# A change to a kernel

A Trainium2 kernel in Tile for eight cores. Each change is traced through the code before it is run; then its result is given, and at the end why.

## The inputs

From the reference program:

~~~python
kernel_name = 'mk_vit_tower_cls_d1_tok_img256_r4_b2dc70'
~~~

The reference program's inputs, by name, type and shape, before any split over the cores:

~~~text
x: bfloat16 [128, 3, 224, 224]
cls_tok: bfloat16 [1, 1, 64]
L0_tok_W: bfloat16 [64, 768]
L0_tok_b: bfloat16 [64]
L0_attn_Wq: bfloat16 [64, 64]
L0_attn_Wk: bfloat16 [64, 64]
L0_ffn_gamma: bfloat16 [64]
L0_ffn_beta: bfloat16 [64]
L0_ffn_Wr: bfloat16 [64, 8]
L0_ffn_br: bfloat16 [8]
L0_ffn_W1: bfloat16 [8, 64, 128]
L0_ffn_b1: bfloat16 [8, 128]
L0_ffn_W2: bfloat16 [8, 128, 64]
L0_ffn_b2: bfloat16 [8, 64]
~~~

## The kernel

This version passes the check below.

~~~python
import random
import numpy as np
import ml_dtypes
import concourse.bass as bass
import concourse.tile as tile
from concourse import mybir
from concourse.libnrt import logical_to_physical_core_id, PhysicalAddress
from concourse.replica_groups import get_dma_mask_from_physical
BF = mybir.dt.bfloat16
F32 = mybir.dt.float32
F32R = mybir.dt.float32r
ACT = mybir.ActivationFunctionType
OP = mybir.AluOpType
AX = mybir.AxisListType
NB = 16
TRIES = 200
SEED_A = 0
SEED_B = 0
N = 197
T = 8 * N
EPS = 1e-5
def input_shard_spec():
    return {"x": (("core_a", "core_b", "hbm"), None, None, None)}
class Op:
    def __init__(self, eng, dur, fn, deps=(), alloc=None, free=None, pri=0, rel=0.0):
        self.eng, self.dur, self.fn, self.deps = eng, dur, fn, [d for d in deps if d is not None]
        self.alloc, self.free = alloc or {}, free or {}
        self.pri, self.rel = pri, rel
        self.t0 = self.end = None
def list_schedule(ops, banks, start, seed):
    rng = random.Random(seed)
    amp = rng.choice((0.0, 0.3, 0.7, 1.2, 2.0)) if seed else 0.0
    grain = rng.choice((0.1, 0.15, 0.3)) if seed else 0.15
    for op in ops:
        op.t0 = op.end = None
        op.p2 = op.pri + amp * rng.gauss(0, 1)
        op.ids = {}
        op.nd = len(op.deps)
    succ = {}
    for op in ops:
        for d in op.deps:
            succ.setdefault(id(d), []).append(op)
    eng = {}
    idle = {k: [(start, i) for i in range(n)] for k, n in banks.items()}
    held = {}
    ready = [(i, op) for i, op in enumerate(ops) if op.nd == 0]
    idx = {id(op): i for i, op in enumerate(ops)}
    rdy = {id(op): op.rel for op in ops}
    left = len(ops)
    while left:
        best = None
        for i, op in ready:
            t = max(rdy[id(op)], eng.get(op.eng, start))
            ok = True
            for k, n in op.alloc.items():
                if n > len(idle[k]):
                    ok = False
                    break
                t = max(t, sorted(idle[k])[n - 1][0] + 0.1)
            if not ok:
                continue
            key = (int(t / grain), op.p2, i)
            if best is None or key < best[0]:
                best = (key, t, i, op)
        if best is None:
            return None
        _, t, i, op = best
        op.t0, op.end = t, t + op.dur
        eng[op.eng] = op.end
        for k, n in op.alloc.items():
            idle[k].sort()
            op.ids[k] = [b_[1] for b_ in idle[k][:n]]
            del idle[k][:n]
        for k, bs in op.free.items():
            for src, j in bs:
                idle[k].append((op.end, src.ids[k][j]))
        ready.remove((i, op))
        for o2 in succ.get(id(op), ()):
            lat = (0.22 if op.eng == "P" else 0.12) if o2.eng != op.eng else 0.0 if op.eng == "P" else 0.13
            rdy[id(o2)] = max(rdy[id(o2)], op.end + lat)
            o2.nd -= 1
            if o2.nd == 0:
                ready.append((idx[id(o2)], o2))
        left -= 1
    return max(o.end for o in ops)
def _consts():
    c = np.zeros((128, 780), np.float32)
    eye = np.eye(128, dtype=np.float32)
    c[:, 0:128] = eye
    blk = np.zeros((128, 128), np.float32)
    blk[0:64, 0:64] = 1.0 / 64
    blk[64:, 64:] = 1.0 / 64
    c[:, 128:256] = eye - blk
    c[:, 256:384] = blk
    c[0:64, 384:448] = np.eye(64)
    c[64:, 448:512] = np.eye(64)
    for h in range(2):
        for s in range(4):
            for e in range(8):
                c[h * 32 + s * 8 + e, 708 + h * 4 + s] = 1.0
                c[e, 516 + h * 32 + s * 8 + e] = 1.0
    c[:, 580:708] = 1.0
    return c.astype(ml_dtypes.bfloat16)
def kernel(tc, ins, outs):
    nc = tc.nc
    with nc.allow_low_precision("bf16 intermediates"):
        _kernel(tc, ins, outs)
def _kernel(tc, ins, outs):
    nc = tc.nc
    x = ins["x"]
    out = outs[0]
    PE, V, S, G, SP = nc.tensor, nc.vector, nc.scalar, nc.gpsimd, nc.sync
    ctab = nc.inline_tensor(_consts(), name="ctab")
    from contextlib import ExitStack
    st = ExitStack()
    with st:
        cp = st.enter_context(tc.sbuf_pool(name="cp", bufs=1))
        sa = ExitStack()
        xp = sa.enter_context(tc.sbuf_pool(name="xp", bufs=2))
        wk = sa.enter_context(tc.sbuf_pool(name="wk", bufs=4))
        pm = sa.enter_context(tc.psum_pool(name="pm", bufs=1))
        Z0 = cp.tile([128, 448], BF, name="Z0")
        V.memset(Z0[:].bitcast(F32), 0.0)
        Wm = cp.tile([128, 256], BF, name="Wm")
        S.activation(Wm[:], Z0[:, 0:256], ACT.Copy, bias=0.5)
        cur = [None, 0]
        pools = {"m": pm}
        def bank(dt=F32, n=512, pk="m"):
            op = cur[0]
            if op is None:
                i = cur[1] % 8
                cur[1] += 1
            else:
                i = op.ids[pk][op.k.get(pk, 0)]
                op.k[pk] = op.k.get(pk, 0) + 1
            return pools[pk].tile([128, n], dt, name=f"{pk}{i}")
        def keep_warm(k, t_):
            for _ in range(k):
                PE.matmul(t_[:, 0:256], Wm[:, 0:128], Wm[:, 0:256], start=True, stop=True)
        ET = mybir.EngineType
        sa.enter_context(tc.manual_schedule(engines={ET.PE, ET.Activation, ET.DVE, ET.Pool, ET.SP}))
        S.preload_act_table_set("natural_log_exp_and_others")
        Wn = cp.tile([64, 4, 1024], BF, name="Wn")
        C = cp.tile([128, 780], BF, name="C")
        SP.dma_start(Wn[:, 0, 0:768], ins["L0_tok_W"][:, :])
        S.dma_start(C[:], ctab[:, :])
        I = C[:, 0:128]
        Cblk = C[:, 128:256]
        Oblk = C[:, 256:384]
        Isel = [C[:, 384:448], C[:, 448:512]]
        gam = cp.tile([128, 1], BF, name="gam")
        bet = cp.tile([64, 1], BF, name="bet")
        Wqk = cp.tile([64, 2, 64], BF, name="Wqk")
        W1r = cp.tile([128, 8, 128], BF, name="W1r")
        W2 = cp.tile([128, 8, 64], BF, name="W2")
        Wrr = cp.tile([128, 8], BF, name="Wrr")
        b1r = cp.tile([8, 128], BF, name="b1r")
        b2r = cp.tile([8, 64], BF, name="b2r")
        BmA = cp.tile([72, 320], BF, name="BmA")
        brr = cp.tile([1, 8], BF, name="brr")
        brow = cp.tile([1, 2, 2, 64], BF, name="brow")
        xo = [[xp.tile([128, 14, 2, 14, 16], BF, name=f"x{col}") for col in range(2)] for o in range(2)]
        def zero(t_, eng):
            dst = t_[:].rearrange("p a b c d -> p a (b c d)")
            if eng is V:
                V.tensor_copy(dst, Z0[:].unsqueeze(1).to_broadcast([128, 14, 448]))
            else:
                S.activation(dst.bitcast(F32), Z0[:].bitcast(F32).unsqueeze(1).to_broadcast([128, 14, 224]), ACT.Copy)
        def load(o):
            n = 0
            for rp in range(2):
                for col in range(2):
                    for r in (2 * rp, 2 * rp + 1):
                        img = 4 * o + r + 8 * col
                        for c in range(3):
                            eng = G if n % 4 == 3 else SP
                            n += 1
                            eng.dma_start(
                                xo[o][col][32 * r + 8 * c:32 * r + 8 * c + 8].rearrange("p a b c d -> p a (b c d)"),
                                x[img, c].rearrange("(ny ph pl) w -> ph ny (pl w)", ph=8, pl=2),
                            )
        AT = cp.tile([128, 128], BF, name="AT")
        zero(xo[0][0], V)
        zero(xo[0][1], V)
        V.memset(AT[:], 0.0)
        S.activation(Wn[:, :, 768:1024].bitcast(F32), Z0[0:64, 0:256].bitcast(F32).unsqueeze(1).to_broadcast([64, 4, 128]),
                     ACT.Copy)
        brow = cp.tile([1, 2, 2, 64], BF, name="brow")
        G.dma_start(brow[:, 0], ins["L0_tok_b"][:].unsqueeze(0).unsqueeze(0).to_broadcast([1, 2, 64]))
        G.dma_start(brow[:, 1], ins["cls_tok"][0].unsqueeze(0).to_broadcast([1, 2, 64]))
        G.dma_start(Wqk[:, 0, :], ins["L0_attn_Wq"][:, :])
        G.dma_start(Wqk[:, 1, :], ins["L0_attn_Wk"][:, :])
        load(0)
        wtile = bank()
        keep_warm(13, wtile)
        S.copy(Wn[:, 1, 0:768], Wn[:, 0, 0:768])
        S.copy(Wn[:, 2, 0:768], Wn[:, 0, 0:768])
        V.tensor_copy(Wn[:, 3, 0:768], Wn[:, 0, 0:768])
        WT = cp.tile([128, 32, 64], BF, name="WT")
        Wv = Wn[:].rearrange("e r (cp q) -> e q (r cp)", q=32)
        for k in range(4):
            wtp = bank()
            for i in range(8):
                PE.matmul(wtp[:, 64 * i:64 * i + 64], Wv[:, 8 * k + i, :], C[0:64, 0:64], start=True, stop=True)
            dst = WT[:, 8 * k:8 * k + 8, :].rearrange("p a b -> p (a b)")
            if k % 2:
                S.copy(dst, wtp[:])
            else:
                V.tensor_copy(dst, wtp[:])
        keep_warm(9, wtile)
        bps = bank()
        for i in range(2):
            PE.matmul(bps[:, i:i + 1], brow[:, i].rearrange("o r e -> o (r e)"), C[0:1, 580:581], start=True, stop=True,
                      skip_group_check=True)
        biasf = cp.tile([128, 1], F32, name="biasf")
        V.tensor_copy(biasf[:], bps[:, 0:1])
        cls = cp.tile([128, 1], F32, name="cls")
        V.tensor_copy(cls[:], bps[:, 1:2])
        atp = bank()
        for h in range(2):
            sl = slice(64 * h, 64 * h + 64)
            PE.matmul(atp[sl, 0:64], Wqk[:, 1, :], Wqk[:, 0, :], start=True, stop=True)
            V.tensor_scalar(AT[sl, sl], atp[sl, 0:64], 0.125, None, OP.mult)
        acp = bank()
        PE.matmul(acp[:, 0:128], Cblk, AT[:], start=True, stop=True)
        ACR = cp.tile([128, 128], F32R, name="ACR")
        V.tensor_copy(ACR[:], acp[:, 0:128])
        zero(xo[1][0], S)
        zero(xo[1][1], S)
        load(1)
        for h in range(2):
            sl = slice(64 * h, 64 * h + 64)
            SP.dma_start(gam[sl, :], ins["L0_ffn_gamma"][:].unsqueeze(1))
            SP.dma_start(W1r[sl, :, :], ins["L0_ffn_W1"].rearrange("e d h -> d e h"))
            G.dma_start(Wrr[sl, :], ins["L0_ffn_Wr"][:, :])
        SP.dma_start(bet[:], ins["L0_ffn_beta"][:].unsqueeze(1))
        SP.dma_start(W2[:], ins["L0_ffn_W2"].rearrange("e h d -> h e d"))
        G.dma_start(b1r[:], ins["L0_ffn_b1"][:, :])
        G.dma_start(b2r[:], ins["L0_ffn_b2"][:, :])
        G.memset(BmA[:].bitcast(F32), 0.0)
        G.dma_start(BmA[64:72, 256:320], ins["L0_ffn_b2"][:, :])
        G.dma_start(brr[:], ins["L0_ffn_br"][:].unsqueeze(0))
        eps1 = cp.tile([128, 1], F32, name="eps1")
        eps2 = cp.tile([128, 1], F32, name="eps2")
        V.memset(eps1[:], EPS)
        V.memset(eps2[:], EPS * EPS)
        WrP = cp.tile([128, 128], F32R, name="WrP")
        V.memset(WrP[:].bitcast(F32), 0.0)
        xhrT = cp.tile([128, T + 64], F32R, name="xhrT")
        V.memset(xhrT[:, T:T + 64].bitcast(F32), 0.0)
        CblkR = cp.tile([128, 128], F32R, name="CblkR")
        V.tensor_copy(CblkR[:], Cblk)
        hTs = []
        for q in range(4):
            hT = cp.tile([128, 2, N], F32R, name=f"hT{q}")
            V.tensor_copy(hT[:, :, 0:1], cls[:].unsqueeze(1).to_broadcast([128, 2, 1]))
            hTs.append(hT)
        xhT = cp.tile([128, T], BF, name="xhT")
        h2T = cp.tile([128, T], BF, name="h2T")
        ops = []
        def add(eng, dur, fn, deps=(), alloc=0, free=0, pri=0, rel=0.0):
            if not isinstance(alloc, dict):
                alloc = {"m": alloc} if alloc else {}
            if not isinstance(free, dict):
                free = {"m": [free] if isinstance(free, tuple) else list(free)} if free else {}
            op = Op(eng, dur, fn, deps, alloc, free, pri, rel)
            ops.append(op)
            return op
        SL = 4
        def patch(qs, rel, pri):
            st_ = {}
            last = first = None
            for t0 in range(0, 32, SL):
                def f(t0=t0):
                    if t0 == 0:
                        for q in qs:
                            for g in range(2):
                                st_[q, g] = bank()
                        if len(qs) == 1:
                            st_["w"] = bank()
                    for t in range(t0, t0 + SL):
                        if len(qs) == 1 and t % 2 == 0:
                            for k in range(2):
                                r = 2 * (1 - qs[0] % 2) + k
                                PE.matmul(
                                    st_["w"][64 * k:64 * k + 64, 0:392], Wm[32 * r:32 * r + 32, 0:64],
                                    Z0[32 * r:32 * r + 32, 0:392], start=True, stop=True,
                                    tile_position=(32 * r, 64 * k), skip_group_check=True,
                                )
                        for col in range(2):
                            for q in qs:
                                o, rp = divmod(q, 2)
                                for g in range(2):
                                    r = 2 * rp + g
                                    PE.matmul(
                                        st_[q, g][64 * col:64 * col + 64, 0:196],
                                        WT[32 * r:32 * r + 32, t, :],
                                        xo[o][col][32 * r:32 * r + 32, :, t // 16, :, t % 16],
                                        start=(t == 0), stop=(t == 31),
                                        tile_position=(32 * r, 64 * col),
                                    )
                last = add("P", 0.163 * SL + 0.1, f, [last], alloc=(3 if len(qs) == 1 else 4) if t0 == 0 else 0,
                           free=(first, 2) if len(qs) == 1 and t0 == 28 else 0, pri=pri, rel=rel)
                first = first or last
            return last, st_, {(q, g): (first, 2 * i + g) for i, q in enumerate(qs) for g in range(2)}
        def unit(q, gs, pt_, pri):
            dep, epb, epf = pt_
            ng = len(gs)
            W = N * ng
            g0 = gs[0]
            f = ng / 2.0
            hT = hTs[q]
            hTf = hT[:, g0:g0 + ng].rearrange("p a b -> p (a b)")
            D = {}
            def A(*a, **k):
                return add(*a, pri=pri, **k)
            ev = []
            for i, g in enumerate(gs):
                if i == 0:
                    ev.append(A("A", 0.31, lambda g=g: S.activation(
                        hT[:, g, 1:N], epb[q, g][:, 0:196], ACT.Identity, bias=biasf[:]), [dep], free=epf[q, g]))
                else:
                    ev.append(A("D", 0.33, lambda g=g: V.tensor_scalar(
                        hT[:, g, 1:N], epb[q, g][:, 0:196], biasf[:], None, OP.add), [dep], free=epf[q, g]))
            def layernorm(tag, srcs, deps, eps, scale, dst):
                def fC():
                    D[tag + "c"] = bank()
                    ss = srcs()
                    for i, s_ in enumerate(ss):
                        PE.matmul(D[tag + "c"][:, 0:W], CblkR[:], s_, start=(i == 0), stop=(i == len(ss) - 1))
                oC = A("P", 0.05 + (0.7 if tag == "b" else 0.35) * f, fC, deps, alloc=1)
                def fS():
                    D[tag + "q"] = wk.tile([128, 394], BF, name="sq")
                    S.activation(D[tag + "q"][:, 0:W], D[tag + "c"][:, 0:W], ACT.Square)
                oS = A("A", 0.05 + 0.33 * f, fS, [oC], free=(oC, 0))
                def fO():
                    D[tag + "v"] = bank()
                    PE.matmul(D[tag + "v"][:, 0:W], Oblk, D[tag + "q"][:, 0:W], start=True, stop=True)
                oO = A("P", 0.05 + 0.33 * f, fO, [oS], alloc=1)
                def fL():
                    D[tag + "l"] = wk.tile([128, 394], F32, name="lv")
                    S.activation(D[tag + "l"][:, 0:W], D[tag + "v"][:, 0:W], ACT.Ln, bias=eps[:], scale=scale)
                oL = A("A", 0.14 + 0.33 * f, fL, [oO], free=(oO, 0))
                def fE():
                    D[tag + "r"] = wk.tile([128, 394], F32, name="rs")
                    S.activation(D[tag + "r"][:, 0:W], D[tag + "l"][:, 0:W], ACT.Exp, scale=-0.5)
                oE = A("A", 0.1 + 0.33 * f, fE, [oL])
                oE.dur += 0.1
                oC2 = A("P", 0.05 + (0.7 if tag == "b" else 0.35) * f, fC, [oL], alloc=1)
                D[tag + "oE"] = oE
                return A("D", 0.06 + 0.42 * f, lambda: V.tensor_tensor(
                    dst(), D[tag + "c"][:, 0:W], D[tag + "r"][:, 0:W], OP.mult), [oE, oC2], free=(oC2, 0))
            def xn_dst():
                D["xnT"] = wk.tile([128, 2, N], BF, name="xnT")
                return D["xnT"][:, 0:ng].rearrange("p a b -> p (a b)")
            def fG():
                D["gp"] = bank()
                PE.matmul(D["gp"][:, 0:W], ACR[:], hTf, start=True, stop=True)
            oX = layernorm("a", lambda: [hTf], ev, eps1, 1.0, xn_dst)
            oG = A("P", 0.33 * f, fG, [D["aoE"].deps[0]], alloc=1)
            def fgT():
                D["gT"] = wk.tile([128, 2, N], BF, name="gT")
                V.tensor_tensor(D["gT"][:, 0:ng].rearrange("p a b -> p (a b)"), D["gp"][:, 0:W], D["ar"][:, 0:W], OP.mult)
            ogT = A("D", 0.06 + 0.42 * f, fgT, [oG, oX], free=(oG, 0))
            def fT():
                D["tp"] = bank(BF, 1024)
                for g in range(ng):
                    for b in range(2):
                        PE.transpose(D["tp"][0:99, 256 * g + 128 * b:256 * g + 128 * b + 128],
                                     D["xnT"][:, g, 98 * b:98 * b + 99], I)
            oT = A("P", 0.44 * f, fT, [oX], alloc=1)
            def fxn():
                D["xn"] = wk.tile([128, 2, 2, 128], BF, name="xn")
                V.tensor_copy(D["xn"][0:99, 0:ng].rearrange("p a b c -> p (a b c)"), D["tp"][0:99, 0:256 * ng])
            oEx = []
            oR = []
            for g in range(ng):
                def fS(g=g):
                    sps = [bank() for h in range(2)]
                    D["s", g] = sps
                    for b in range(2):
                        for h in range(2):
                            sl = slice(64 * h, 64 * h + 64)
                            PE.matmul(sps[h][0:99, b * N:(b + 1) * N], D["xnT"][sl, g, 98 * b:98 * b + 99],
                                      D["gT"][sl, g, :], start=True, stop=True)
                oS = A("P", 0.45, fS, [ogT] + ([oR[0][0]] if g else []), alloc=2)
                rr = []
                for h in range(2):
                    def fR(g=g, h=h):
                        nm = wk.tile([128, 2], BF, name="nm", bufs=16)
                        V.tensor_reduce(nm[0:99], D["s", g][h][0:99, 0:394].rearrange("p (b n) -> p b n", b=2), AX.X,
                                        OP.max, negate=True)
                        D["n", g, h] = nm
                    rr.append(A("D", 0.48, fR, [oS], free=(oS, h)))
                oR.append(rr)
            oxn = A("D", 0.05 + 0.28 * f, fxn, [oT], free=(oT, 0))
            for g in range(ng):
                def fST(g=g):
                    stp = [bank() for h in range(2)]
                    D["t", g] = stp
                    for b in range(2):
                        for h in range(2):
                            sl = slice(64 * h, 64 * h + 64)
                            PE.matmul(stp[h][0:99, b * N:(b + 1) * N], D["gT"][sl, g, 98 * b:98 * b + 99],
                                      D["xnT"][sl, g, :], start=(b == 0), stop=False, skip_group_check=True)
                oST0 = A("P", 0.45, fST, [oR[g][0]], alloc=2)
                for h in range(2):
                    def fN(g=g, h=h):
                        for b in range(2):
                            PE.matmul(D["t", g][h][0:99, b * N:b * N + 98],
                                      D["n", g, h][0:98, 0:1].to_broadcast([98, 99]),
                                      C[0:98, 0:98], start=False, stop=False, skip_group_check=True)
                            PE.matmul(D["t", g][h][0:99, b * N + 98:(b + 1) * N],
                                      D["n", g, h][0:99, 1:2].to_broadcast([99, 99]),
                                      C[0:99, 0:99], start=False, stop=True, skip_group_check=True)
                    oN = A("P", 0.4, fN, [oST0, oR[g][h]])
                    def fX(g=g, h=h):
                        pt = wk.tile([128, 2, N], BF, name="pt", bufs=16)
                        S.activation(pt[0:99].rearrange("p b n -> p (b n)"), D["t", g][h][0:99, 0:394], ACT.Exp)
                        D["p", g, h] = pt
                    oEx.append(A("A", 0.38, fX, [oN], free=(oST0, h)))
            def fDA(g):
                if g == 0:
                    D["dn"] = bank()
                    D["av"] = bank()
                for dst, lhs in ((D["dn"], None), (D["av"], D["xn"])):
                    for b, k in ((0, 98), (1, 99)):
                        for h in range(2):
                            sl = slice(64 * h, 64 * h + 64)
                            PE.matmul(dst[sl, g * N:(g + 1) * N],
                                      C[0:k, 580:644] if lhs is None else lhs[0:k, g, b, sl], D["p", g, h][0:k, b, :],
                                      start=(b == 0), stop=(b == 1), skip_group_check=True)
            oDA = []
            for g in range(ng):
                oDA.append(A("P", 0.8, lambda g=g: fDA(g), oEx + [oxn] + oDA, alloc=2 if g == 0 else 0))
            def fLd():
                D["ld"] = wk.tile([128, 394], F32, name="lv")
                S.activation(D["ld"][:, 0:W], D["dn"][:, 0:W], ACT.Ln)
            oLd = A("A", 0.05 + 0.33 * f, fLd, oDA, free=(oDA[0], 0))
            def fRd():
                D["rd"] = wk.tile([128, 394], F32, name="rs")
                S.activation(D["rd"][:, 0:W], D["ld"][:, 0:W], ACT.Exp, scale=-1.0)
            oRd = A("A", 0.2 + 0.33 * f, fRd, [oLd])
            def fU():
                D["u"] = wk.tile([128, 394], F32R, name="u")
                V.tensor_tensor(D["u"][:, 0:W], D["av"][:, 0:W], D["rd"][:, 0:W], OP.mult)
            oU = A("D", 0.06 + 0.42 * f, fU, [oRd], free=(oDA[0], 1))
            lo = 394 * q + N * g0
            cs = slice(lo, lo + W)
            oX2 = layernorm("b", lambda: [hTf, D["u"][:, 0:W]], [oU], eps2, 1.0 + EPS, lambda: xhrT[:, cs])
            A("G", 0.4 + 0.4 * f, lambda: G.tensor_copy(xhT[:, cs], xhrT[:, cs].bitcast(F32)), [oX2])
            A("G", 0.4 + 0.8 * f, lambda: G.tensor_tensor(
                h2T[:, cs], D["u"][:, 0:W].bitcast(F32), hTf.bitcast(F32), OP.add), [oU])
            return oX2
        W1g = cp.tile([128, 8, 128], BF, name="W1g")
        W1p = cp.tile([128, 2, 8, 128], BF, name="W1p")
        b1p = cp.tile([128, 8], F32, name="b1p")
        gamf = cp.tile([128, 1], F32, name="gamf")
        brb = cp.tile([128, 8], F32, name="brb")
        Bm = cp.tile([64, 8, 64], BF, name="Bm")
        def f_w1g():
            V.tensor_copy(gamf[:], gam[:])
            V.tensor_scalar(W1g[:], W1r[:], gamf[:], None, OP.mult)
            for h in range(2):
                sl = slice(64 * h, 64 * h + 64)
                V.tensor_scalar(WrP[sl, 8 * h:8 * h + 8], Wrr[sl, :], gamf[sl, :], None, OP.mult)
        fps = {}
        def f_fold_pe():
            fp = fps[0] = bank()
            for e in range(8):
                PE.matmul(fp[:, e:e + 1], W1r[0:64, e, :], bet[:], start=(e == 0), stop=False, skip_group_check=True)
            PE.matmul(fp[:, 0:8], b1r[:], C[0:8, 0:8], start=False, stop=True, skip_group_check=True)
            fp2 = fps[1] = fp[:, 16:24]
            PE.matmul(fp2[:, 0:8], bet[:].to_broadcast([64, 128]), Wrr[0:64, :], start=True, stop=False)
            PE.matmul(fp2[:, 0:8], C[0:1, 580:708], brr[:], start=False, stop=True)
            fp3 = fps[2] = fp[:, 64:128]
            PE.matmul(fp3[0:64, 0:64], C[0:8, 516:580], b2r[:], start=True, stop=True)
        def f_fold_dve():
            V.tensor_copy(b1p[:], fps[0][:, 0:8])
            V.tensor_copy(brb[:], fps[1][:, 0:8])
            b2rep = cp.tile([64, 64], BF, name="b2rep")
            V.tensor_copy(b2rep[:], fps[2][0:64, 0:64])
            V.tensor_tensor(
                Bm[:], C[0:64, 708:716].unsqueeze(2).to_broadcast([64, 8, 64]),
                b2rep[:].unsqueeze(1).to_broadcast([64, 8, 64]), OP.mult,
            )
            V.tensor_copy(BmA[0:32, 0:256], Bm[0:32, 0:4].rearrange("p s d -> p (s d)"))
        ws = {}
        wTs = {}
        A0, B0, LO = 1024, 1280, T - 64
        HB = 1320
        HL = HB - 64
        def router(g, pk, deps, pri, use_tanh, rel=0.0):
            nI = 13 if g == 2 else 8
            nT = 72 if g == 2 else 64
            D = {}
            def tl(nm, shp=(8,)):
                return cp.tile([128, 13] + list(shp), F32, name=nm, bufs=1)[:, 0:nI]
            def bc(a_):
                return a_.unsqueeze(2).to_broadcast([128, nI, 8])
            def f_pe():
                lp = D["lp"] = bank(pk=pk)
                lpv = lp[:, 0:128].rearrange("p (s e) -> p s e", e=16)
                if g < 2:
                    sts = [xhrT[:, 512 * g + s_:512 * g + 512:4] for s_ in range(4)]
                else:
                    sts = [xhrT[:, A0 + s_:A0 + 256:2] for s_ in range(2)]
                    sts += [xhrT[:, B0 - 216 + s_:B0 + 296:4] for s_ in range(4)]
                    sts += [xhrT[:, c0:c0 + 128] for c0 in (LO, LO - 64)]
                for i, st in enumerate(sts):
                    PE.matmul(lpv[:, i, :], st, WrP[:, 0:16], start=True, stop=True)
            o1 = add("P", 2.3 if g == 2 else 1.1, f_pe, deps, alloc={pk: 1}, pri=pri, rel=rel)
            seq = [o1]
            def d(dur, fn, free=0, deps=()):
                seq.append(add("D", dur, fn, [seq[-1]] + list(deps), free={pk: [(o1, 0)]} if free else 0, pri=pri))
                return seq[-1]
            L = tl(f"L{g}")
            m1, m2, dd, th, w2 = (tl(f"{n_}{g}", ()) for n_ in ("m1", "m2", "dd", "th", "w2"))
            e1, e2, L2, df = (tl(f"{n_}{g}") for n_ in ("e1", "e2", "L2", "df"))
            w = cp.tile([128, 9, 8], F32, name=f"wful{g}")
            wb = cp.tile([128, 72], BF, name=f"wb{g}")
            ws[g] = w
            def f_l():
                lpv = D["lp"][:, 0:128].rearrange("p (s e) -> p s e", e=16)
                k = 0
                for a_, n_ in ((0, 4),) if g < 2 else ((0, 2), (2, 4)):
                    V.tensor_tensor(
                        L[:, k:k + 2 * n_].rearrange("p (h s) e -> p h s e", h=2),
                        lpv[:, a_:a_ + n_, :].rearrange("p s (h e) -> p h s e", h=2),
                        brb[:].unsqueeze(1).unsqueeze(1).to_broadcast([128, 2, n_, 8]), OP.add)
                    k += 2 * n_
                if g == 2:
                    for h in range(2):
                        sl = slice(64 * h, 64 * h + 64)
                        V.tensor_tensor(L[sl, 12], lpv[sl, 6 + h, 8 * h:8 * h + 8], brb[sl, :], OP.add)
            d(0.4 if g == 2 else 0.16, f_l, free=1)
            d(0.26, lambda: V.tensor_reduce(m1, L, AX.X, OP.max))
            d(0.26, lambda: V.tensor_tensor(e1, L, bc(m1), OP.is_equal))
            d(0.26, lambda: V.scalar_tensor_tensor(L2, e1, -1e30, L, OP.mult, OP.add))
            d(0.26, lambda: V.tensor_reduce(m2, L2, AX.X, OP.max))
            o2 = d(0.15, lambda: V.tensor_tensor(dd, m2, m1, OP.subtract))
            if use_tanh:
                o3 = add("A", 0.15, lambda: S.activation(th, dd, ACT.Tanh, scale=0.5), [o2], pri=-5)
            else:
                o3 = add("A", 0.15, lambda: S.activation(th, dd, ACT.Exp), [o2], pri=pri)
            d(0.2, lambda: V.tensor_tensor(e2, L2, bc(m2), OP.is_equal))
            d(0.2, lambda: V.tensor_tensor(df, e2, e1, OP.subtract))
            if use_tanh:
                d(0.2, lambda: V.tensor_scalar(w2, th, 0.5, 0.5, OP.mult, OP.add), deps=[o3])
            else:
                d(0.2, lambda: V.tensor_scalar(w2, th, 1.0, None, OP.add), deps=[o3])
                d(0.2, lambda: V.reciprocal(w2, w2))
                d(0.2, lambda: V.tensor_tensor(w2, w2, th, OP.mult))
            d(0.25, lambda: V.tensor_tensor(df, df, bc(w2), OP.mult))
            if g < 2:
                o4 = d(0.25, lambda: V.tensor_tensor(w[:, 0:8], e1, df, OP.add))
                d(0.2, lambda: V.tensor_copy(wb[:, 0:64], w[:, 0:8].rearrange("p i e -> p (i e)")))
            else:
                ws_ = cp.tile([128, 104], BF, name="wsrc")
                d(0.25, lambda: V.tensor_tensor(ws_[:].rearrange("p (i e) -> p i e", e=8), e1, df, OP.add))
                def f_perm():
                    pw = D["pw"] = bank(pk=pk)
                    PE.matmul(pw[:, 0:32], I, ws_[:, 0:32], start=True, stop=True, skip_group_check=True)
                    PE.matmul(pw[:, 64:72], I, ws_[:, 96:104], start=True, stop=True, skip_group_check=True)
                    for h in range(2):
                        PE.matmul(pw[64 * h:64 * h + 64, 32:64], C[:, 54:118], ws_[:, 32 + 32 * h:64 + 32 * h],
                                  start=True, stop=True, skip_group_check=True)
                o7 = add("P", 0.5, f_perm, [seq[-1]], alloc={pk: 1}, pri=pri)
                d(0.2, lambda: V.tensor_copy(wb[:], D["pw"][:, 0:72]), deps=[o7])
                o4 = add("D", 0.2, lambda: V.tensor_copy(w[:, 0:9].rearrange("p i e -> p (i e)"), D["pw"][:, 0:72]), [seq[-1]],
                         free={pk: [(o7, 0)]}, pri=pri)
            def f_t():
                tp = D["tp"] = bank(BF, 1024, pk)
                PE.transpose(tp[0:nT, 0:128], wb[:, 0:nT], I)
            o5 = add("P", 0.3, f_t, [seq[-1]], alloc={pk: 1}, pri=pri)
            def f_c():
                wT = cp.tile([nT, 128], BF, name=f"wT{g}")
                V.tensor_copy(wT[:], D["tp"][0:nT, 0:128])
                wTs[g] = wT
            o6 = add("D", 0.2, f_c, [o5], free={pk: [(o5, 0)]}, pri=pri)
            return o4, o6
        def emit(ops, pk, sends=()):
            order = sorted(ops, key=lambda o_: o_.t0)
            busy = {}
            for op in ops:
                for k, bs in op.free.items():
                    for src, j in bs:
                        busy.setdefault((k, src.ids[k][j]), []).append((src.t0, op.end))
            pend = None
            sends = sorted(sends, key=lambda x_: x_[0].end)
            for op in order:
                while sends and sends[0][0].end <= op.t0:
                    sends.pop(0)[1]()
                if op.eng == "P":
                    if pend is not None and op.t0 - pend > 0.25:
                        for i in reversed(range(NBANK[pk])):
                            if all(b_ < pend - 0.3 or a_ > op.t0 + 0.3 for a_, b_ in busy.get((pk, i), [])):
                                keep_warm(round((op.t0 - pend) * 0.65 / 0.13), pools[pk].tile([128, 512], F32, name=f"{pk}{i}"))
                                break
                    pend = op.end
                cur[0], op.k = op, {}
                op.fn()
                cur[0] = None
            for x_ in sends:
                x_[1]()
        def search(ops, banks, start, seed, tag):
            best = (list_schedule(ops, banks, start, seed), seed)
            if TRIES:
                for sd in range(TRIES):
                    m = list_schedule(ops, banks, start, sd)
                    if m is not None and (best[0] is None or m < best[0]):
                        best = (m, sd)
                list_schedule(ops, banks, start, best[1])
                print("EST", tag, best)
        NBANK = {"m": 8, "z": 2, "y": 3, "a": 1}
        PW = 0.62
        p0, p1 = patch((0,), 8.4, 0), patch((1,), 12.3, 1)
        p2 = p3 = patch((2, 3), 19.4, 2)
        q0 = unit(0, (0, 1), p0, 0)
        q1 = unit(1, (0, 1), p1, 1)
        q2 = unit(2, (0, 1), p2, 2)
        q3 = unit(3, (0, 1), p3, 3)
        oW = add("D", 0.8, f_w1g, rel=24.0, pri=9)
        def f_w1p():
            G.memset(W1p[:].bitcast(F32), 0.0)
            for h in range(2):
                sl = slice(64 * h, 64 * h + 64)
                G.tensor_scalar(W1p[sl, h], W1r[sl], gamf[sl, :], None, OP.mult)
        add("G", 6.0, f_w1p, [oW], pri=9)
        oF = add("P", 1.2, f_fold_pe, rel=24.0, pri=9, alloc=1)
        oB = add("D", 1.0, f_fold_dve, [oF], free=(oF, 0), pri=9)
        router(0, "m", [q0, q1, oW, oB], 9, False)
        for op in ops:
            if op.eng == "P":
                op.dur *= PW
        search(ops, {"m": 8}, 7.0, SEED_A, "A")
        emit(ops, "m")
        sa.close()
        sb = st.enter_context(tc.sbuf_pool(name="sb", bufs=1, reuse_waits="tile"))
        for k, nm in (("z", "pz"), ("y", "py"), ("a", "pa")):
            pools[k] = st.enter_context(tc.psum_pool(name=nm, bufs=1, reuse_waits="tile"))
        hm = sb.tile([128, 8, 2, HB], BF, name="hm")
        hmB = sb.tile([128, 8, 2, 256], BF, name="hmB")
        WO = (512, 512, 320, 256)
        outsb = [cp.tile([128, w_], BF, name=f"os{g}") for g, w_ in enumerate(WO)]
        recv = [cp.tile([128, 8, w_], BF, name=f"rv{g}") for g, w_ in enumerate(WO)]
        ops.clear()
        GL = {}
        def up(g):
            lo, hi = ((0, 512), (512, A0), (A0, HB), (0, 256))[g]
            src = (((0, 512),), ((512, A0),), ((A0, B0), (LO + 24, T)), ((B0, LO + 24),))[g]
            n = hi - lo
            for e in range(8):
                Z = {}
                def f_u(e=e, Z=Z):
                    z = Z[0] = bank(F32, 1024, "z").rearrange("p (h n) -> p h n", h=2)
                    for h in range(2):
                        sl = slice(64 * h, 64 * h + 64)
                        k = 0
                        for a_, b_ in src:
                            if g < 2:
                                PE.matmul(z[:, h, k:k + b_ - a_], W1g[sl, e, :], xhT[sl, a_:b_], start=True, stop=True)
                            else:
                                PE.matmul(z[:, h, k:k + b_ - a_], W1p[:, h, e, :], xhT[:, a_:b_], start=True, stop=True,
                                          skip_group_check=True)
                            k += b_ - a_
                oU = add("P", n * 0.00083 + 0.2 if g < 2 else n * 0.00166 + 0.05, f_u, alloc={"z": 1}, pri=0)
                def f_g(e=e, Z=Z):
                    S.activation((hm if g < 3 else hmB)[:, e, :, lo:hi], Z[0][:, :, 0:n], ACT.Gelu, bias=b1p[:, e:e + 1])
                GL[g, e] = add("A", 0.145 + 2 * n * 0.000833, f_g, [oU], free={"z": [(oU, 0)]}, pri=1)
        accs = {}
        def down(g, wdep, tdep, pri):
            def f_s():
                acc = accs[g] = bank(pk="a").rearrange("p (h f) -> p h f", h=2)
                PE.matmul(acc.rearrange("p h f -> p (h f)"), wTs[g][:], Bm[:].rearrange("p s d -> p (s d)"),
                          start=True, stop=False, skip_group_check=True)
                for h in range(2):
                    for s in range(4):
                        PE.matmul(acc[:, h, 64 * s:64 * s + 64], h2T[:, 512 * g + s:512 * g + 512:4], Isel[h],
                                  start=False, stop=False, skip_group_check=True)
            last = oS = add("P", 1.2, f_s, [tdep], alloc={"a": 1}, pri=pri)
            ids = [oS]
            for ep in range(4):
                for h in range(2):
                    X = {}
                    def f_y(ep=ep, h=h, X=X):
                        Y = X[0] = bank(pk="y").rearrange("p (e s d) -> p e s d", e=2, s=4)
                        for ei in range(2):
                            for s in range(4):
                                PE.matmul(Y[:, ei, s, :], hm[:, 2 * ep + ei, h, 512 * g + s:512 * g + 512:4],
                                          W2[:, 2 * ep + ei, :], start=True, stop=True, skip_group_check=True)
                    oY = add("P", 0.48, f_y, [GL[g, 2 * ep], GL[g, 2 * ep + 1]], alloc={"y": 1}, pri=pri)
                    def f_w(ep=ep, h=h, X=X):
                        wy = X[1] = sb.tile([128, 2, 4, 64], BF, name="wy", bufs=8)
                        wv = ws[g][:, 4 * h:4 * h + 4, 2 * ep:2 * ep + 2].rearrange("p s e -> p e s")
                        V.tensor_tensor(wy[:], X[0], wv.unsqueeze(3).to_broadcast([128, 2, 4, 64]), OP.mult)
                    oW = add("D", 0.61, f_w, [oY, wdep], free={"y": [(oY, 0)]}, pri=pri)
                    def f_p(X=X):
                        G.tensor_tensor(X[1][:, 0], X[1][:, 0], X[1][:, 1], OP.add)
                    oP = add("G", 0.6, f_p, [oW], pri=pri)
                    def f_i(ep=ep, h=h, X=X):
                        PE.matmul(accs[g][:, h, :], I, X[1][:, 0].rearrange("p s d -> p (s d)"),
                                  start=False, stop=(ep == 3), skip_group_check=True)
                    ids.append(add("P", 0.22, f_i, [oP, oS], pri=pri))
            return add("D", 0.6, lambda: V.tensor_copy(outsb[g][:], accs[g].rearrange("p h f -> p (h f)")), ids, free={"a": [(oS, 0)]}, pri=pri)
        def down_packed(g, base, i0, left, wdep, tdep, pri):
            ks = slice(8 * i0, 8 * i0 + 32)
            def f_s():
                acc = accs[g] = bank(pk="a" if left else "y")
                if left:
                    PE.matmul(acc[:, 0:320], wTs[2][:], BmA[:], start=True, stop=False, skip_group_check=True)
                else:
                    PE.matmul(acc[:, 0:256], wTs[2][ks, :], Bm[ks, i0:i0 + 4].rearrange("p s d -> p (s d)"),
                              start=True, stop=False, skip_group_check=True)
                for i in range(4):
                    for h in ((i // 2,) if left else range(2)):
                        if left:
                            PE.matmul(acc[:, 64 * i:64 * i + 64], h2T[:, base + i % 2:base + 256:2], Isel[h],
                                      start=False, stop=False, skip_group_check=True)
                        else:
                            PE.matmul(acc[64 * h:64 * h + 64, 64 * i:64 * i + 64], h2T[:, base + i:base + 256:4], Isel[h],
                                      start=False, stop=False, skip_group_check=True)
                if left:
                    for h in range(2):
                        PE.matmul(acc[64 * h:64 * h + 64, 256:320], h2T[:, LO:LO + 64], Isel[h], start=False, stop=False,
                                  skip_group_check=True)
            pa_ = "a" if left else "y"
            oS = add("P", 1.2, f_s, [tdep, *([GL[3, 4]] if not left else [])], alloc={pa_: 1}, pri=pri)
            ids = [oS]
            hb = A0
            gu = 2 if left else 3
            def piece(gels, f_y, wview, f_i, dur):
                X = {}
                def f_y_():
                    X[0] = bank(pk="y")
                    f_y(X[0])
                oY = add("P", dur, f_y_, gels, alloc={"y": 1}, pri=pri)
                def f_w():
                    X[1] = sb.tile([128, 512], BF, name="wy", bufs=8)
                    wv, n0 = wview()
                    k = n0 // 64
                    V.tensor_tensor(X[1][:].rearrange("p (e s d) -> p e s d", s=k, d=64),
                                    X[0].rearrange("p (e s d) -> p e s d", s=k, d=64),
                                    wv.unsqueeze(3).to_broadcast([128, 8 // k, k, 64]), OP.mult)
                oW = add("D", 0.61, f_w, [oY, wdep], free={"y": [(oY, 0)]}, pri=pri)
                oP = oW
                if left:
                    oP = add("G", 0.6, lambda: G.tensor_tensor(X[1][:, 0:256], X[1][:, 0:256], X[1][:, 256:512], OP.add),
                             [oW], pri=pri)
                ids.append(add("P", 0.22 if left else 0.44, lambda: f_i(X[1]), [oP, oS], pri=pri))
            for ep in range(4):
                def f_y(Y, ep=ep):
                    Y = Y.rearrange("p (e s d) -> p e s d", e=2, s=4)
                    for ei in range(2):
                        for i in range(4):
                            if left:
                                st = hm[:, 2 * ep + ei, i // 2, hb + i % 2:hb + 256:2]
                            else:
                                st = hmB[:, 2 * ep + ei].rearrange("p h n -> p (h n)")[:, i:512:4]
                            PE.matmul(Y[:, ei, i, :], st, W2[:, 2 * ep + ei, :], start=True, stop=True, skip_group_check=True)
                def f_i(wy, ep=ep):
                    for ei in range(1 if left else 2):
                        PE.matmul(accs[g][:, 0:256], I, wy[:, 256 * ei:256 * ei + 256],
                                  start=False, stop=(ep == 3), skip_group_check=True)
                piece([GL[gu, 2 * ep], GL[gu, 2 * ep + 1]], f_y,
                      lambda ep=ep: (ws[2][:, i0:i0 + 4, 2 * ep:2 * ep + 2].rearrange("p s e -> p e s"), 256), f_i, 0.48)
            if left:
                def f_y(Y):
                    Y = Y.rearrange("p (e d) -> p e d", e=8)
                    for e in range(8):
                        for h in range(2):
                            PE.matmul(Y[64 * h:64 * h + 64, e, :], hm[:, e, h, HL:HB], W2[:, e, :], start=True, stop=True,
                                      skip_group_check=True)
                def f_i(wy):
                    for e in range(4):
                        PE.matmul(accs[g][:, 256:320], I, wy[:, 64 * e:64 * e + 64], start=False, stop=(e == 3),
                                  skip_group_check=True)
                piece([GL[2, e] for e in range(8)], f_y,
                      lambda: (ws[2][:, 8, :].unsqueeze(2), 64), f_i, 1.0)
            n = 320 if left else 256
            return add("D", 0.1 + n * 0.00104, lambda: V.tensor_copy(outsb[g][:], accs[g][:, 0:n]), ids,
                       free={pa_: [(oS, 0)]}, pri=pri)
        ov = out.rearrange("(rh b) n d -> rh (b n) d", rh=16)
        ovh = out.rearrange("(r h b) n d -> h r (b n) d", h=2, r=8)
        with tc.collective(replica_groups=[list(range(8))], shared_outs=[r_[:] for r_ in recv], sems=4) as cc:
            state = {"first": True}
            PS = (4, 4, 2)
            def dst(g, lo, hi):
                return ov[lo:hi, 512 * g:512 * g + 128 * PS[g], :].rearrange("rh (p s) d -> p rh (s d)", s=PS[g])
            def own(g):
                eng = SP if g < 2 else S
                if g < 3:
                    eng.dma_start(dst(g, 0, 2), outsb[g][:, 0:128 * PS[g]].rearrange("p (h f) -> p h f", h=2))
                for h in range(2):
                    if g == 2:
                        eng.dma_start(ovh[h, 0, LO + 24:T, :], outsb[g][64 * h + 24:64 * h + 64, 256:320])
                    if g == 3:
                        eng.dma_start(ovh[h, 0, B0:B0 + 256, :].rearrange("(p s) d -> p (s d)", s=4),
                                      outsb[g][64 * h:64 * h + 64, :])
            def send(g):
                if g < 2:
                    own(g)
                for arm in tc.SwitchCoreId([mybir.EngineType.Pool, mybir.EngineType.SP], n=256):
                    lg = arm.logical
                    r = lg % 8
                    base = lg - r
                    ph = [logical_to_physical_core_id(base + k, arm.node_id_4) for k in range(8)]
                    if r != 0:
                        mask = get_dma_mask_from_physical(int(arm) % 128, ph[0])
                        pa_ = PhysicalAddress.from_phys(ph[0], node_id=arm.node_id_4)
                        cc.remote_dma(recv[g][:, r], outsb[g][:], remote_sem=cc.sems[g],
                                      pid=pa_.pnc, routing_id=pa_.rid, dma_engine_mask=mask)
                    else:
                        inc = sum(bin(get_dma_mask_from_physical(ph[k], ph[0])).count("1") for k in range(1, 8))
                        if state["first"]:
                            cc.wait_entry_barrier(synchronizes=[r_[:] for r_ in recv])
                        cc.wait_inc(cc.sems[g], inc, acquire=[recv[g][:]])
                        if g < 2:
                            SP.dma_start(dst(g, 2, 16), recv[g][:, 1:8].rearrange("p r (h f) -> p (r h) f", h=2))
                        elif g == 2:
                                for h in range(2):
                                    SP.dma_start(ovh[h, 1:8, A0:A0 + 256, :].rearrange("r (p s) d -> p r (s d)", s=2),
                                                 recv[g][:, 1:8, 128 * h:128 * h + 128])
                                    SP.dma_start(ovh[h, 1:8, LO + 24:T, :].rearrange("r t d -> t r d"),
                                                 recv[g][64 * h + 24:64 * h + 64, 1:8, 256:320])
                        else:
                            for h in range(2):
                                SP.dma_start(ovh[h, 1:8, B0:B0 + 256, :].rearrange("r (p s) d -> p r (s d)", s=4),
                                             recv[g][64 * h:64 * h + 64, 1:8])
                state["first"] = False
            r1w, r1t = router(1, "y", [], 1.5, True, rel=0.5)
            r2w, r2t = router(2, "y", [], 2.5, True, rel=2.0)
            for g in range(4):
                up(g)
            ends = [down(0, None, None, 2), down(1, r1w, r1t, 3), down_packed(2, A0, 0, True, r2w, r2t, 4),
                    down_packed(3, B0, 4, False, r2w, r2t, 5)]
            for op in ops:
                if op.eng == "P":
                    op.dur *= PW
            search(ops, {"z": 2, "y": 3, "a": 1}, 0.0, SEED_B, "B")
            with tc.manual_schedule(engines={ET.PE, ET.Activation, ET.DVE, ET.Pool, ET.SP}):
                emit(ops, "y", [(ends[g], lambda g=g: send(g)) for g in range(4)])
                own(2)
                own(3)
~~~

## The check

Each version is built for the chip and then run in the instruction-level simulator with its race detector on. The run must end, and the outputs must be finite and agree with the reference within bounds. A version can fail by a data race, a semaphore race, a deadlock, NaN or inf, wrong values, a read of memory that it has not written, or a refusal by the build. The simulator fills memory that was never written with NaN and refuses most reads of bytes that still belong to an earlier tile. Tile gives a tile its slot at its first write; tiles of one tag take their slots in the order in which the code first writes them, while other ready work may be reordered; a deadlock over slots is found when the kernel is built. The race detector takes semaphore waits and drains, with what follows from them, as order. Queue order serves between TensorE's matmuls and transposes, except in the row-tile case below; on another engine it does not order a compute instruction's write after an earlier compute instruction's read, whatever the distance. It also counts as data races, when nothing orders them, two engines on one PSUM bank and 32-partition quadrant, reads included; two matmuls from different row tiles of one tiling mode into one bank and quadrant; and two Pool instructions in which different Q7 cores both read or both write the same 16 partitions, the cores being counted from each operand's start partition. A wait on an engine's compute instruction covers its earlier compute instructions. Most reads of SBUF or PSUM bytes last written under another tensor's name are refused, padding included.

## Change 1, to the kernel above

~~~diff
--- before.py
+++ after.py
@@ -498,21 +498,24 @@
                 return cp.tile([128, 13] + list(shp), F32, name=nm, bufs=1)[:, 0:nI]
             def bc(a_):
                 return a_.unsqueeze(2).to_broadcast([128, nI, 8])
-            def f_pe():
-                lp = D["lp"] = bank(pk=pk)
-                lpv = lp[:, 0:128].rearrange("p (s e) -> p s e", e=16)
-                if g < 2:
-                    sts = [xhrT[:, 512 * g + s_:512 * g + 512:4] for s_ in range(4)]
-                else:
-                    sts = [xhrT[:, A0 + s_:A0 + 256:2] for s_ in range(2)]
-                    sts += [xhrT[:, B0 - 216 + s_:B0 + 296:4] for s_ in range(4)]
-                    sts += [xhrT[:, c0:c0 + 128] for c0 in (LO, LO - 64)]
-                for i, st in enumerate(sts):
-                    PE.matmul(lpv[:, i, :], st, WrP[:, 0:16], start=True, stop=True)
-            o1 = add("P", 2.3 if g == 2 else 1.1, f_pe, deps, alloc={pk: 1}, pri=pri, rel=rel)
-            seq = [o1]
-            def d(dur, fn, free=0, deps=()):
-                seq.append(add("D", dur, fn, [seq[-1]] + list(deps), free={pk: [(o1, 0)]} if free else 0, pri=pri))
+            if g < 2:
+                sts = [xhrT[:, 512 * g + s_:512 * g + 512:4] for s_ in range(4)]
+            else:
+                sts = [xhrT[:, A0 + s_:A0 + 256:2] for s_ in range(2)]
+                sts += [xhrT[:, B0 - 216 + s_:B0 + 296:4] for s_ in range(4)]
+                sts += [xhrT[:, c0:c0 + 128] for c0 in (LO, LO - 64)]
+            o1 = op_ = None
+            for i, st in enumerate(sts):
+                def f_pe(i=i, st=st):
+                    if i == 0:
+                        D["lp"] = bank(pk=pk)
+                    PE.matmul(D["lp"][:, 16 * i:16 * i + 16], st, WrP[:, 0:16], start=True, stop=True, skip_group_check=True)
+                op_ = add("P", 0.29, f_pe, deps + [op_], alloc={pk: 1} if i == 0 else 0, pri=pri, rel=rel)
+                o1 = o1 or op_
+            seq = [op_]
+            E2, X2, DU = (G, "G", 0.35) if g == 2 else (V, "D", 0.2)
+            def d(dur, fn, free=0, deps=(), eng="D"):
+                seq.append(add(eng, dur, fn, [seq[-1]] + list(deps), free={pk: [(o1, 0)]} if free else 0, pri=pri))
                 return seq[-1]
             L = tl(f"L{g}")
             m1, m2, dd, th, w2 = (tl(f"{n_}{g}", ()) for n_ in ("m1", "m2", "dd", "th", "w2"))
@@ -534,30 +537,30 @@
                         sl = slice(64 * h, 64 * h + 64)
                         V.tensor_tensor(L[sl, 12], lpv[sl, 6 + h, 8 * h:8 * h + 8], brb[sl, :], OP.add)
             d(0.4 if g == 2 else 0.16, f_l, free=1)
-            d(0.26, lambda: V.tensor_reduce(m1, L, AX.X, OP.max))
-            d(0.26, lambda: V.tensor_tensor(e1, L, bc(m1), OP.is_equal))
-            d(0.26, lambda: V.scalar_tensor_tensor(L2, e1, -1e30, L, OP.mult, OP.add))
-            d(0.26, lambda: V.tensor_reduce(m2, L2, AX.X, OP.max))
-            o2 = d(0.15, lambda: V.tensor_tensor(dd, m2, m1, OP.subtract))
+            d(0.2, lambda: V.tensor_reduce(m1, L, AX.X, OP.max))
+            d(DU, lambda: E2.tensor_tensor(e1, L, bc(m1), OP.is_equal), eng=X2)
+            d(0.2, lambda: V.scalar_tensor_tensor(L2, e1, -1e30, L, OP.mult, OP.add))
+            d(0.2, lambda: V.tensor_reduce(m2, L2, AX.X, OP.max))
+            o2 = d(DU, lambda: E2.tensor_tensor(dd, m2, m1, OP.subtract), eng=X2)
             if use_tanh:
                 o3 = add("A", 0.15, lambda: S.activation(th, dd, ACT.Tanh, scale=0.5), [o2], pri=-5)
             else:
                 o3 = add("A", 0.15, lambda: S.activation(th, dd, ACT.Exp), [o2], pri=pri)
-            d(0.2, lambda: V.tensor_tensor(e2, L2, bc(m2), OP.is_equal))
-            d(0.2, lambda: V.tensor_tensor(df, e2, e1, OP.subtract))
+            d(DU, lambda: E2.tensor_tensor(e2, L2, bc(m2), OP.is_equal), eng=X2)
+            d(DU, lambda: E2.tensor_tensor(df, e2, e1, OP.subtract), eng=X2)
             if use_tanh:
-                d(0.2, lambda: V.tensor_scalar(w2, th, 0.5, 0.5, OP.mult, OP.add), deps=[o3])
+                d(DU, lambda: E2.tensor_scalar(w2, th, 0.5, 0.5, OP.mult, OP.add), deps=[o3], eng=X2)
             else:
-                d(0.2, lambda: V.tensor_scalar(w2, th, 1.0, None, OP.add), deps=[o3])
-                d(0.2, lambda: V.reciprocal(w2, w2))
-                d(0.2, lambda: V.tensor_tensor(w2, w2, th, OP.mult))
-            d(0.25, lambda: V.tensor_tensor(df, df, bc(w2), OP.mult))
+                d(DU, lambda: E2.tensor_scalar(w2, th, 1.0, None, OP.add), deps=[o3], eng=X2)
+                d(DU, lambda: E2.reciprocal(w2, w2), eng=X2)
+                d(DU, lambda: E2.tensor_tensor(w2, w2, th, OP.mult), eng=X2)
+            d(DU, lambda: E2.tensor_tensor(df, df, bc(w2), OP.mult), eng=X2)
             if g < 2:
                 o4 = d(0.25, lambda: V.tensor_tensor(w[:, 0:8], e1, df, OP.add))
                 d(0.2, lambda: V.tensor_copy(wb[:, 0:64], w[:, 0:8].rearrange("p i e -> p (i e)")))
             else:
                 ws_ = cp.tile([128, 104], BF, name="wsrc")
-                d(0.25, lambda: V.tensor_tensor(ws_[:].rearrange("p (i e) -> p i e", e=8), e1, df, OP.add))
+                d(DU, lambda: E2.tensor_tensor(ws_[:].rearrange("p (i e) -> p i e", e=8), e1, df, OP.add), eng=X2)
                 def f_perm():
                     pw = D["pw"] = bank(pk=pk)
                     PE.matmul(pw[:, 0:32], I, ws_[:, 0:32], start=True, stop=True, skip_group_check=True)
@@ -635,6 +638,8 @@
                 op.dur *= PW
         search(ops, {"m": 8}, 7.0, SEED_A, "A")
         emit(ops, "m")
+        last = {i: max([o_.end for o_ in ops for src, j in o_.free.get("m", ()) if src.ids["m"][j] == i] or [0]) for i in range(4, 8)}
+        keep_warm(8, pm.tile([128, 512], F32, name=f"m{min(last, key=last.get)}"))
         sa.close()
         sb = st.enter_context(tc.sbuf_pool(name="sb", bufs=1, reuse_waits="tile"))
         for k, nm in (("z", "pz"), ("y", "py"), ("a", "pa")):
@@ -828,8 +833,8 @@
                                 SP.dma_start(ovh[h, 1:8, B0:B0 + 256, :].rearrange("r (p s) d -> p r (s d)", s=4),
                                              recv[g][64 * h:64 * h + 64, 1:8])
                 state["first"] = False
-            r1w, r1t = router(1, "y", [], 1.5, True, rel=0.5)
-            r2w, r2t = router(2, "y", [], 2.5, True, rel=2.0)
+            r1w, r1t = router(1, "y", [], 1.5, True, rel=0.3)
+            r2w, r2t = router(2, "y", [], 2.5, True, rel=5.0)
             for g in range(4):
                 up(g)
             ends = [down(0, None, None, 2), down(1, r1w, r1t, 3), down_packed(2, A0, 0, True, r2w, r2t, 4),
~~~

### Trace

1. The hunks, in order.
   - Router logits: one `f_pe` with all matmuls becomes one P op per stationary. They share `D["lp"]` (one bank of `pk`), columns `16*i:16*i+16`, and gain `skip_group_check=True`. `d` gains `eng`. `E2, X2, DU` select Pool for g == 2.
   - Router chain: for g == 2, `e1`, `dd`, `e2`, `df` (twice), `w2` and `ws_` move from DVE to Pool. Durations change.
   - After `emit(ops, "m")`: `last` is computed and `keep_warm(8, ...)` writes a fresh tile of tag m4..m7.
   - `rel` becomes 0.3 for router 1 and 5.0 for router 2.

2. Does each split op find its bank? `emit` sets `cur[0], op.k = op, {}`, and `bank(pk=pk)` runs only under `if i == 0`, whose op carries `alloc={pk: 1}`. At i = 0 the slot is `op.ids[pk][0]`. At i = 3 and i = 7 only `D["lp"]` is read, set by the chained predecessor. `deps + [op_]` is a list for all three calls (`[q0, q1, oW, oB]`, `[]`, `[]`), and `Op` drops the leading None. `o1 = o1 or op_` keeps the first op, so `free={pk: [(o1, 0)]}` refers to the op that has `ids`. The defaults `i=i, st=st` bind each trip; `st` is now a local of `router`, so it does not touch the outer ExitStack. This closes.

3. Are the written columns those read? For g < 2, four matmuls write columns 0..63, and `f_l` reads slots 0..3. For g == 2, `sts` has 2+4+2 = 8 entries, columns 0..127; `f_l` reads slots 0,1, then 2..5, then 6 and 7. Each matmul has `start=True`, which by the Trainium skill's PSUM page clears bits and not data across the bank, so earlier slots keep their values, and none is accumulated again. `skip_group_check` drops only a check of accumulation groups. No slot is unwritten.

4. Can other work enter the bank between the split matmuls? The list scheduler holds the bank from the first op until `f_l` ends, because only `f_l` frees `(o1, 0)`. The gap filler in `emit` takes bank i only if its `busy` intervals, `(src.t0, op.end)`, lie outside the gap; for this bank that runs from `o1.t0` to the end of `f_l`. Interleaved TensorE ops therefore use other banks. `f_l` depends on the last matmul, and MATMULs complete in program order by the skill's PSUM page; Tile also waits on the tile's writers. No same-bank meeting arises.

5. Can the bank bookkeeping lock? Group 2 `oY` takes a y bank, and its `f_w` waits for `r2w`, while router 2 needs y banks for lp, pw and tp one after another. With `rel=5.0` the chain starts later. Group 2 `oY` needs `GL[2, 2*ep]`, behind 16 earlier gelus of 0.145 + 1024*0.000833 = 1.0 each, so about 16. Router 2, at pri 2.5 against 4, starts near 5 with a chain of some 6, plus contention. If a seed did fill all three banks, `best is None` returns None and `search` discards that seed. A kept schedule is feasible, and emission by `t0` puts every freeing op before the next allocation. So a cycle over bank slots does not reach Tile from a kept order.

6. Are the Pool operands legal? `L`, `e1`, `L2`, `m1`, `m2`, `dd`, `th`, `df`, `w2` and `ws_` are all `cp.tile`, hence SBUF. The PSUM readers, `f_l`, the two copies of `D["pw"]` and `f_c`, stay on V, so the rule that GpSimd cannot touch PSUM is kept. `E2.reciprocal` sits in the `else` branch of `use_tanh`, reached only by router 0, where `E2` is V. `tensor_tensor` and `tensor_scalar` are already issued from G in this kernel; the new parts include `OP.is_equal`, `OP.subtract` and immediate scalars. The skill's engine table lists ordinary elementwise work on GpSimd as slower, not illegal; on the compare op in particular the Trainium skill does not say. Shapes are [128,13,8] with a step-0 inner broadcast, and [128,13]. The bf16 `ws_` output is inside `allow_low_precision`.

7. Are Pool accesses ordered? The GPSIMD page warns that consecutive Pool instructions are no barrier between Q7 cores. Every new operand starts at partition 0 and spans 128, so core k touches partitions 16k..16k+15 in each of them. `df` is written by subtract, then read and written in place by mult, then read by the `ws_` add. These are tile accesses that Tile tracks and gives semaphore waits, as are the hand-overs `e1` (Pool) to `L2` (V), `m2` (V) to `dd` (Pool), and `th` (ACT) to `w2` (Pool). No unordered pair appears.

8. Do the values hold? `e1` is 1.0 where L equals its fp32 maximum; both are fp32 copies of the same bits. `L2`, `m2`, `e2`, `df` and `w2 = 0.5*th + 0.5` keep their formulas. Each tile has a single name per g, and its reader follows its writer in the chain. The values agree with the earlier version's.

9. Does moving work to the Pool queue stall it against `send`? Core 0's arm holds a wait for the seven peers' increments. Peers' arms for r != 0 only send, with no `cc.wait_inc`. Router 2 ops behind such a wait are delayed on core 0, and peers finish regardless. Group 0's outputs do not depend on router 2, so there is no circular wait.

10. Is the new warm tile safe? `last` is built over phase A `ops` before `ops.clear()`; every `src` there allocates from "m", so `src.ids["m"]` exists, and an unused bank gives 0. Tags m4..m7 exist already (`bank()` with `cur[0]` None names m0..m7 in turn), so no ninth bank is taken. All earlier users of the bank have been emitted, so the tile's first write waits only for issued work. `Wm` is in `cp` and fully written. The matmuls write columns 0..255 and nobody reads them. K = 128 uses the whole array, not a row tile of the patch's mode.

11. What follows the warm tile? `sa.close()` ends the pool, and z, y, a open with `reuse_waits="tile"`, so each of their tiles waits for the old tile on its own bank. Their first writers are TensorE matmuls with `start=True` (as in the routers, `f_u`, `f_s` and `f_y`), which complete after the warm ones, and readers see only bytes the new tile wrote. No stale byte is read.

12. Weighing: nothing in the printed lines yields a race, lock or changed value. The riskiest new access is the Pool chain on `e1` and `df`, closed by Tile's waits and equal start partitions; the remaining doubt is builder acceptance of `is_equal` on Pool. The forecast is a pass.

Verdict before the run: it passes the check (chance of passing: 84 in 100).

### Result

The version was refused by the build.

~~~text
AssertionError: tensor_tensor on nc.gpsimd: is_equal with in0 dt.float32, in1 dt.float32 and out dt.float32 has no Pool-engine datapath: with a floating-point out the Pool engine runs only pow, or add, subtract and mult on floating-point inputs (neuron-cc: NCC_IBIR766 "the Pool engine only supports pow/add/subtract/mult for float TensorTensor", or NCC_IXCG966 / NCC_IXCG083 when in0 is a 32- or 64-bit integer); use nc.vector.tensor_tensor
~~~

## Trying a fix

The message says that the Pool engine has no datapath for a `tensor_tensor` with `is_equal` when in0, in1 and out are float32. In `router`, change 1 sets `E2` to `G` for g == 2, and `tl` allocates `L`, `m1` and `e1` as `F32`; the first such call is therefore the `e1` line, which issues `OP.is_equal` on `nc.gpsimd`. The `e2` line has the same slip with `L2` and `m2`. Step 6 took the compare for legal, and step 12 kept only a doubt. The repair tried here issues both compares on VectorE. The moved two-tensor operations left are subtract, mult and add, which the message allows with floating-point inputs, so they stay on Pool. Changing `E2` itself would undo those moves as well.

~~~diff
--- before.py
+++ after.py
@@ -539,5 +539,5 @@
             d(0.4 if g == 2 else 0.16, f_l, free=1)
             d(0.2, lambda: V.tensor_reduce(m1, L, AX.X, OP.max))
-            d(DU, lambda: E2.tensor_tensor(e1, L, bc(m1), OP.is_equal), eng=X2)
+            d(0.2, lambda: V.tensor_tensor(e1, L, bc(m1), OP.is_equal))
             d(0.2, lambda: V.scalar_tensor_tensor(L2, e1, -1e30, L, OP.mult, OP.add))
             d(0.2, lambda: V.tensor_reduce(m2, L2, AX.X, OP.max))
@@ -547,5 +547,5 @@
             else:
                 o3 = add("A", 0.15, lambda: S.activation(th, dd, ACT.Exp), [o2], pri=pri)
-            d(DU, lambda: E2.tensor_tensor(e2, L2, bc(m2), OP.is_equal), eng=X2)
+            d(0.2, lambda: V.tensor_tensor(e2, L2, bc(m2), OP.is_equal))
             d(DU, lambda: E2.tensor_tensor(df, e2, e1, OP.subtract), eng=X2)
             if use_tanh:
~~~

Both compares now run on VectorE, as in the passing version, and the remaining Pool `tensor_tensor` calls use subtract, mult and add on float32. The `e1` and `e2` tiles pass from VectorE to Pool through tracked accesses, with all operands starting at partition 0. The refusal may have hidden another one, such as the two-immediate `tensor_scalar` on Pool, and the altered durations give the searched order a new shape. Neither has a visible fault, so a pass is expected. Chance of passing: 86 in 100.

The patched version passed the check.

The pass confirms that the build accepts the moves left on Pool, the two-immediate `tensor_scalar` included; the patched version was not run on a chip, and no hunk was tested alone. The patch cures the fault for the check and gives up only router 2's two compares on Pool. The forecast's "on float32" is not true of every remaining call: `f_p` adds BF tiles, and `ws_` is BF.

## Why change 1 failed

The rule that decides the case comes from the message: with a floating-point out, a Pool `tensor_tensor` runs only pow, or add, subtract and mult on floating-point inputs. In the kernel before the change both comparisons stood on `V`, so the rule never applied to them.

On a chip. The build refuses this version, so no program exists and nothing reaches a chip.

The trace in hindsight. Step 6 went wrong. It had tested memory (SBUF, no PSUM) and shapes but not the operation together with its dtypes, and rested on elementwise work on GpSimd being "slower, not illegal". Step 12 named "builder acceptance of `is_equal` on Pool" as the remaining doubt and still forecast a pass.

The printed code showed the gap: the earlier kernel's Pool `tensor_tensor` calls use only `OP.add`, its Pool `tensor_scalar` uses `OP.mult`, and every `OP.is_equal` is on `V`. `OP.subtract` and the immediate scalars were new on Pool as well, and the patched version passed with them.

Step 9 also misplaced a stall: `cc.wait_inc` by default executes nothing and holds no engine; later accesses to the acquired `recv[g]` wait. Its conclusion of no circular wait stands.

To carry over. When elementwise instructions move from the Vector engine to Pool, check each one's operation together with its dtypes: with floating-point inputs and output, Pool `tensor_tensor` takes add, subtract, mult and pow, not `is_equal`.
